# A change to a kernel

A Trainium2 kernel in raw Bass. Each change is traced through the code before it is run; then its result is given, and at the end why.

## The inputs

The reference program's inputs, by name, type and shape:

~~~text
L0_attn_x: float32 [8, 512, 256]
L0_attn_wq: float32 [64, 256]
L0_attn_wk: float32 [64, 256]
L0_attn_wv: float32 [64, 256]
L0_attn_wo: float32 [256, 64]
L0_ffn_gate_w: float32 [8, 256]
L0_ffn_wg: float32 [8, 256, 352]
L0_ffn_wu: float32 [8, 256, 352]
L0_ffn_wd: float32 [8, 352, 256]
L0_ffn_swg: float32 [256, 704]
L0_ffn_swu: float32 [256, 704]
L0_ffn_swd: float32 [704, 256]
L1_attn_Wq: float32 [256, 256]
L1_attn_bq: float32 [256]
L1_attn_Wk: float32 [256, 256]
L1_attn_bk: float32 [256]
L1_attn_Wv: float32 [256, 256]
L1_attn_bv: float32 [256]
L1_attn_Wp: float32 [256, 256]
L1_attn_bp: float32 [256]
L1_ffn_W1: float32 [8, 256, 1024]
L1_ffn_W2: float32 [8, 1024, 256]
L1_ffn_Wg: float32 [256, 8]
L1_ffn_bg: float32 [8]
~~~

## The kernel

This version passes the check below. Parts that the changes do not touch are left out, as marked.

~~~python
import itertools
from contextlib import ExitStack
import concourse.bass as bass
from concourse import mybir
F32 = mybir.dt.float32
F32R = mybir.dt.float32r
BF16 = mybir.dt.bfloat16
I32 = mybir.dt.int32
ALU = mybir.AluOpType
ACT = mybir.ActivationFunctionType
AX = mybir.AxisListType
P = 128
B, N, E = 8, 512, 256
TPB = N // P
# ... lines 15 to 20 stand in the diff
SI = 704
# ... lines 22 to 25 left out
G = 4
# ... lines 27 to 34 left out
SC = [P] * 5 + [SI - 5 * P]
# ... lines 36 to 42 stand in the diff
NU = B * NG
# ... lines 44 to 50 left out
LIST_N = [end - first for first, end in zip(LIST_FIRST, LIST_END)]
# ... lines 52 to 72 left out
def due(step, k):
    return [b for b in range(B) if BEGIN[b] + k == step]
def chunk(step, k):
    n = step - LEAD - k
    return [divmod(n, NC)] if 0 <= n < NC * BM else []
# ... lines 78 to 101 left out
    return max(i - 1, 0) * P, min(i + 2, TPB) * P
# ... lines 103 to 109 stand in the diff
        for first, norm in ((36, 3), (-15, 2)):
            for b, _ in batch(step, first):
# ... lines 112 to 117 stand in the diff
        def sb(name, shape, dt=F32):
# ... lines 119 to 125 stand in the diff
        def over(name, word, shape, dt):
# ... lines 127 to 132 left out
        work = sb("work", [P, 8192])
        ident = sb("ident", [P, P])
        before = sb("before", [P, P])
# ... lines 136 to 142 stand in the diff
        b_p = sb("b_p", [P, E])
        stats = sb("stats", [P, 2 * TPB, 6])
        mv = sb("mv", [P, NT, 2])
        veps = sb("veps", [P, NT])
        rstd = sb("rstd", [P, NT])
        less = sb("less", [P, NT])
        shift = sb("shift", [P, NT])
# ... lines 150 to 156 left out
        top_w = sb("top_w", [P, 2, NT])
# ... lines 158 to 167 left out
        psum = ctx.enter_context(nc.psum_tensor("psum", [P, 8, 512], F32))
        def carve(t, at, *shape):
            n = 1
            for s in shape:
                n *= s
            v = t[:, at:at + n]
            names = "abcd"[:len(shape)]
            if len(shape) > 1:
                v = v.rearrange(f"p ({' '.join(names)}) -> p {' '.join(names)}",
                                **{k: s for k, s in zip(names, shape)})
            return v
        wu0 = carve(arena, 0, NX, EC, 2 * INTER)
        wd0 = carve(arena, 11264, NX, DC, E)
        sgu = carve(arena, 17408, EC, 2, (NC - 1) * P)
# ... lines 182 to 191 stand in the diff
        first_got = carve(arena, 11840, 2 * TPB, E)
        v32 = carve(arena, 9792, 2, TPB, H, 2 * DH)
# ... lines 194 to 204 left out
        sc1, eq1, cand1 = (carve(arena, 15168 + TPB * NX * i, TPB, NX) for i in range(3))
# ... lines 206 to 216 left out
        which = carve(work, 4512 + NB1 * NX, NB1)
# ... lines 218 to 222 left out
        xn = carve(work, 0, 2, TPB, E)
# ... lines 224 to 230 stand in the diff
        y0 = carve(work, 5376, 3, E)
        hsil = carve(work, 6144, 2, INTER)
# ... lines 233 to 240 left out
        x_in = a["x"].rearrange("b (t p) c -> p b t c", p=P)
        out_rows = out.rearrange("b n c -> (b n) c")
        heads = lambda v: v.rearrange("p (h d) -> p h d", d=DH)
        scale = (3.0 / D0) ** 0.5
# ... lines 245 to 250 stand in the diff
        normed_kept = [sem(f"normed_kept{i}") for i in range(2)]
        tokens_kept = [sem(f"tokens_kept{b}") for b in range(B)]
        xrow_got = [sem(f"xrow_got{i}") for i in range(4)]
        rows_got = [sem(f"rows_got{i}") for i in range(3)]
        result_kept = [sem(f"result_kept{i}") for i in range(3)]
        qk_placed = [sem(f"qk_placed{i}") for i in range(SLOTS)]
        strips_kept = [sem(f"strips_kept{i}") for i in range(2)]
        gathered = [sem(f"gathered{i}") for i in range(2 * TPB)]
        out_kept = [sem(f"out_kept{i}") for i in range(3)]
        bank_full = [sem(f"bank_full{i}") for i in range(8)]
# ... lines 261 to 274 left out
        (pads_zeroed, key_pads_made, pads_made, moe_added, bias_added, v_made, hi_made, lo_made, maxima_placed,
         mx_made, maxima_made, p_exped, p_masked, less_made, shift_made, oT_made, rec_made, o_made, oT2_act, oT2_dve, proj_added) = (
            sem(n) for n in (
# ... lines 278 to 280 left out
        aTs_read, pieces_read, count_made, masks_zeroed, token_step = (
            sem(n) for n in ("aTs_read", "pieces_read", "count_made", "masks_zeroed", "token_step"))
        block = ctx.enter_context(nc.Block())
        done, bank_of, in_bank = {}, {}, {}
        fills = [0] * 8
# ... lines 286 to 297 stand in the diff
                return en_made, k[0] + 1
# ... lines 299 to 306 stand in the diff
            if kind == "y":
# ... lines 308 to 353 left out
        def fill(e, key, bk):
            if bk in in_bank:
                e.wait_ge(*emptied(*in_bank[bk]))
            fills[bk] += 1
            in_bank[bk], bank_of[key], done[key] = key, bk, (bank_full[bk], fills[bk])
        turns = {}
        def next_of(ring):
            n = turns.get(ring, 0)
            turns[ring] = n + 1
            return ring[n % len(ring)]
# ... lines 364 to 368 left out
        def a_ring(s):
            return (6, 7) if s >= LEAD else (6, 7, 0, 1, 2, 3, 4, 5)
# ... lines 371 to 380 left out
            return pT_slots[(u * TPB + j) % 5]
# ... lines 382 to 393 stand in the diff
                e.wait_ge(normed_kept[n % 2], 16 * len(before_it))
# ... lines 395 to 402 left out
        hot_b = [carve(work, INVERT_AT + 4 * CH * P // 2 + i * HOT_B, HOT_B).bitcast(BF16)
# ... lines 404 to 449 stand in the diff
            m.then_inc(bank_full[bk], 1)
        def pe_fold(e, b, ring):
# ... lines 452 to 475 stand in the diff
                bk = pair[0]
                fill(e, ("up", b, c, 1), bk)
# ... lines 478 to 481 left out
                m.then_inc(bank_full[bk], 1)
# ... lines 483 to 510 left out
        def pe_piece(e, n, ring):
# ... lines 512 to 515 left out
            last = TOP[0] * NT // CH - 1
# ... lines 517 to 521 left out
            if n == last:
                m.then_inc(bank_full[bk], 1)
# ... lines 524 to 553 stand in the diff
                if n >= 0:
# ... lines 555 to 656 left out
        def pe_values(e, u, ring):
# ... lines 658 to 667 left out
            m.then_inc(bank_full[bk], 1)
        def pe_out_rows(e, u, ring):
# ... lines 670 to 672 left out
            for t in range(TPB):
# ... lines 674 to 684 stand in the diff
            bk = bank_of["qk", b, c, i]
            n0 = (1 - i) * E + c * P
            m = e.matmul(psum[:, bk, :], w_qkv[:, k, n0:n0 + P], xnT[:, xs, k, :], start=(k == 0), stop=(k == EC - 1))
# ... lines 688 to 694 stand in the diff
                m = e.matmul(psum[:, bk, 0:E], xnT[:, xs, k, t * P:(t + 1) * P], w_qkv[:, k, 2 * E:3 * E],
                             start=(k == 0), stop=(k == EC - 1))
            m.then_inc(bank_full[bk], 1)
# ... lines 698 to 757 left out
        def pe_attention(e):
            for s in range(FIRST_STEP, LAST_STEP):
                ring = m_ring(s)
                for half in range(2):
# ... lines 762 to 775 left out
                    else:
# ... lines 777 to 780 left out
                        for b, t in v_due(s):
# ... lines 782 to 788 stand in the diff
# ... lines 789 to 808 left out
        def _(e):
# ... lines 810 to 812 left out
# ... lines 813 to 874 stand in the diff
# ... lines 875 to 879 left out
        def act_turned_rows(e, l, b, xsT):
            if b >= 2:
                e.wait_ge(*done["up0" if l == 0 else "up1", b - 2, 1])
            e.wait_ge(*done["rows", l, b])
# ... lines 884 to 896 left out
        def act_attention(e):
# ... lines 898 to 900 left out
            for s in range(FIRST_STEP, LAST_STEP):
# ... lines 902 to 907 left out
# ... lines 908 to 914 stand in the diff
                    e.wait_ge(*done["values", u])
                    e.activation(oT, psum[:, bank_of["values", u], :], ACT.Copy).then_inc(oT_made, 1)
# ... lines 917 to 920 left out
                for b, _ in batch(s, 28):
                    if b > 0:
                        e.wait_ge(*done["residual", b - 1, 1])
                    e.wait_ge(*done["project", b, 0])
                    e.activation(oT2[:, 0, :], psum[:, bank_of["project", b, 0], :], ACT.Copy).then_inc(oT2_act, 1)
# ... lines 926 to 933 left out
# ... lines 934 to 948 stand in the diff
            w = window(j)[1] - window(j)[0]
            if half == 0 and u == 0 and j == 0:
# ... lines 951 to 954 left out
            for i in range(2):
# ... lines 956 to 960 left out
                elif i == 1:
                    e.activation(pT(u, j)[:, hd - 1:hd + 1, 0:w], psum[:, bk, :].rearrange("p (h n) -> p h n", h=2), ACT.Exp,
                                 scale=1.0 / E ** 0.5).then_inc(p_exped, 1)
# ... lines 964 to 970 left out
        def act_high(e, b, c, i):
# ... lines 972 to 976 left out
            e.activation(hi[:, i, :], psum[:, bank_of["qk", b, c, i], :], ACT.Identity,
                         bias=b_qk[:, i, c:c + 1]).then_inc(hi_made, 1)
# ... lines 979 to 985 left out
        def _(e):
# ... lines 987 to 990 left out
# ... lines 991 to 997 stand in the diff
            e.wait_ge(stats_made, n_stats[0])
            for t in ts:
# ... lines 1000 to 1002 left out
            s = slice(b * TPB, (b + 1) * TPB)
            if norm >= 2:
# ... lines 1005 to 1030 stand in the diff
            e.wait_ge(rows_made, 1)
# ... lines 1032 to 1035 left out
            e.tensor_scalar(blk_first[:, :], blk_no[:, 0:NT], float(P), None, ALU.mult)
# ... lines 1037 to 1088 stand in the diff
                b3, c3 = divmod(n - 3, NC)
                if c3 == NC - 1:
                    e.wait_ge(*done["y", b3, 1])
                else:
                    e.wait_ge(aTs_read, b3 * (NC - 1) + c3 + 1)
            e.wait_ge(sil_made, n + 1)
            e.wait_ge(*done["up", b, c, 1])
            e.tensor_tensor(aT_s[0:w, n % 3, :], sil[0:w, n % 2, :], psum[0:w, bank_of["up", b, c, 1], :],
                            ALU.mult).then_inc(aTs_made, 1)
        def dve_shared_add(e, b, banks):
# ... lines 1099 to 1107 stand in the diff
            top, nblk, at = TOP[0], NBLK0, ROUTE_AT
# ... lines 1109 to 1212 left out
            yield
# ... lines 1214 to 1220 stand in the diff
                e.tensor_scalar(ints[0], slot_of[:, j, :], P - 1, None, ALU.bitwise_and)
# ... lines 1222 to 1226 left out
                for q in range(NT // CH):
                    n = j * (NT // CH) + q
                    s = n % 4
                    ts = slice(q * CH, (q + 1) * CH)
# ... lines 1231 to 1271 left out
        def dve_pick(e, b):
            wide = lambda v: v.rearrange("p (t o) -> p t o", o=1).broadcast_to([P, TPB, NX])
# ... lines 1274 to 1281 stand in the diff
            yield from dve_link(e, e.tensor_reduce(best, sc1, AX.X, ALU.max))
            yield from dve_link(e, e.tensor_tensor(eq1, sc1, wide(best), ALU.is_equal))
# ... lines 1284 to 1289 left out
            e.tensor_tensor_scan(sums.rearrange("p x t -> p (x t)"), restart1, chosen.rearrange("p x t -> p (x t)"), 0.0, ALU.mult, ALU.add).then_inc(picked, 1)
# ... lines 1291 to 1397 left out
        def dve_attention(e):
# ... lines 1399 to 1403 left out
            for s in range(FIRST_STEP, LAST_STEP):
# ... lines 1405 to 1414 left out
                for b, _ in batch(s, 29):
# ... lines 1416 to 1418 left out
                    e.tensor_copy(oT2[:, 1, :], psum[:, bank_of["project", b, 1], :]).then_inc(oT2_dve, 1)
# ... lines 1420 to 1425 left out
                for b, t in v_due(s - 1):
# ... lines 1427 to 1438 stand in the diff
                    for hd in (2, 3):
# ... lines 1440 to 1469 left out
        def dve_add_fetched(e, t, j):
            src, got, n = got_slot(t, j)
            if j == 0:
                e.wait_ge(s_added, t // TPB + 1)
# ... lines 1474 to 1480 stand in the diff
                e.wait_ge(pads_made, 1)
# ... lines 1482 to 1513 left out
        def dve_out_rows(e, u):
# ... lines 1515 to 1523 left out
            e.tensor_tensor(o[:, :, G * DH * g:G * DH * (g + 1)].rearrange("p t (h d) -> p t h d", h=G), v[:, :, :, 0:DH],
                            rec.rearrange("p t (h i) -> p t h i", i=1).broadcast_to([P, TPB, G, DH]),
                            ALU.mult).then_inc(o_made, 1)
        def dve_residual(e, b, half):
# ... lines 1528 to 1535 stand in the diff
            dve_experts0(e)
# ... lines 1537 to 1555 left out
        def pool_scale(e, norm, b):
# ... lines 1557 to 1559 left out
            if norm >= 2:
                e.wait_ge(less_made, norm_number(norm, b) + 1)
                e.wait_ge(rstd_made, NORM[norm, b] + 1)
                e.tensor_tensor(shift[:, s], less[:, s], rstd[:, s], ALU.mult).then_inc(shift_made, 1)
        def pool_rows(e, l, b, xs, n=NT * P):
            if b >= 3:
                e.wait_ge(*done["rows", l, b - 3])
# ... lines 1567 to 1569 left out
        def pool_experts0(e):
            e.wait_ge(tokens_made, 1)
# ... lines 1572 to 1578 stand in the diff
                    e.wait_ge(rows_got[b % 3], 16 * (b // 3 + 1))
                    pool_key_pads(e, b // 4 - 1)
        def pool_fetch(e, t, j):
            dst, got, _ = got_slot(t, j)
# ... lines 1583 to 1589 left out
            e.indirect_dma_start(out=dst, out_offset=None, in_=results,
                                 in_offset=bass.IndirectOffsetOnAxis(ap=slot_of[:, j, t:t + 1], axis=0)
                                 ).then_inc(got, 16)
        def pool_key_pads(e, i):
# ... lines 1594 to 1600 stand in the diff
            e.wait_ge(pads_zeroed, i + 1)
            e.affine_select(out=ones_at[:, 0::2, :], in_=ones_at[:, 0::2, :].bitcast(F32), compare_op=ALU.is_ge, fill=0.0, base=1,
                            pattern=[[0, G // 2], [0, N]], channel_multiplier=-1)
            e.affine_select(out=ones_at[:, 1::2, :], in_=ones_at[:, 1::2, :].bitcast(F32), compare_op=ALU.is_ge, fill=0.0, base=-2,
                            pattern=[[0, G // 2], [0, N]], channel_multiplier=1).then_inc(key_pads_made, 1)
# ... lines 1606 to 1610 left out
        def pool_attention(e):
# ... lines 1612 to 1621 stand in the diff
                    w = window(j)[1] - window(j)[0]
# ... lines 1623 to 1626 left out
                    if j < TPB - 1:
                        m = e.affine_select(out=pT(u, j)[:, :, w - P:w], in_=pT(u, j)[:, :, w - P:w], compare_op=ALU.is_ge,
                                            fill=0.0, base=0, pattern=[[0, G], [-1, P]], channel_multiplier=1)
# ... lines 1630 to 1711 left out
        def sp_second_weights(e, k):
# ... lines 1713 to 1717 left out
            e.dma_start(w2_now[k % 2].rearrange("p c n -> p (c n)"),
# ... lines 1719 to 1725 stand in the diff
                e.dma_start(sgu[:, :, i, :], cols[:, :, 0:at]).then_inc(sh_loaded, 16)
# ... lines 1727 to 1735 left out
                            a["wd"][:, c * P:c * P + IC[c], :].rearrange("x p n -> p x n")).then_inc(wd0_loaded, 16)
# ... lines 1737 to 1743 stand in the diff
        def _(e):
# ... lines 1745 to 1768 left out
def kernel(**inputs):
# ... lines 1770 to 1772 left out
# ... lines 1773 to 1782 stand in the diff
        "bqkT": np.concatenate([g["L1_attn_bk"], g["L1_attn_bq"]]).reshape(-1, P).T, "bv": g["L1_attn_bv"],
# ... lines 1784 to 1794 left out
~~~

## The check

Each version is built for the chip and then run in the instruction-level simulator with its race detector on. The run must end, and the outputs must be finite and agree with the reference within bounds. A version can fail by a data race, a semaphore race, a deadlock, NaN or inf, wrong values, a read of memory that it has not written, or a refusal by the build. The simulator fills memory that was never written with NaN and refuses most reads of bytes that still belong to an earlier tile.

## Change 1, to the kernel above

~~~diff
--- before.py
+++ after.py
@@ -15,6 +15,8 @@
 NT = B * TPB
 EC = E // P
 D0 = 64
+XW = E + 8
+KVG, WA = 2 * D0 + 8, 3 * D0 + 8
 NX = 8
 TOP = (2, 1)
 INTER = 352
@@ -36,7 +38,7 @@
 NC = len(SC)
 HC = HID // P
 CH = 4
-BEGIN, LEAD, LAST_STAGE = (0, 1, 2, 4, 6, 8, 10, 12), 10, 10
+BEGIN, LEAD, LAST_STAGE = (0, 1, 2, 4, 6, 8, 10, 12), 8, 7
 BM = B - 2
 MIX_STEPS = LEAD + NC * BM + 2
 ROUTED_AT = BEGIN[-1] + LAST_STAGE + 1
@@ -103,7 +105,7 @@
 def norm_numbers():
     number = {}
     for step in range(MIX_STEPS):
-        for k, norm in ((7, 1), (0, 0)):
+        for k, norm in ((5, 1), (0, 0)):
             for b in due(step, k):
                 number[norm, b] = len(number)
     for step in range(FIRST_STEP, LAST_STEP):
@@ -112,6 +114,7 @@
                 number[norm, b] = len(number)
     return number
 NORM = norm_numbers()
+TURNED = {k: n for n, k in enumerate(k for k in NORM if k[0])}
 def build(nc, a, out):
     ctx = ExitStack()
     with ctx:
@@ -119,7 +122,7 @@
             return ctx.enter_context(nc.sbuf_tensor(name, shape, dt))
         def sem(name):
             return ctx.enter_context(nc.semaphore(name))
-        X = sb("X", [P, NT, E])
+        X = sb("X", [P, NT, XW])
         ARENA = 32768
         arena_at = nc.sbuf_base
         arena = sb("arena", [P, ARENA])
@@ -136,7 +139,7 @@
         ones = sb("ones", [P, P])
         mask = sb("mask", [P, 3 * P], BF16)
         logits = sb("logits", [P, NT, NX])
-        w_gate = sb("w_gate", [P, 2, EC, NX])
+        w_gate = sb("w_gate", [P, EC, NX])
         b_gate = sb("b_gate", [P, NX])
         b_qk = sb("b_qk", [P, 2, EC])
         b_v = sb("b_v", [P, E])
@@ -182,10 +185,12 @@
         sgu_last = carve(arena, 17408 + EC * 2 * (NC - 1) * P, EC, 2 * SC[NC - 1])
         sdn = carve(arena, 20224, NC, E)
         xnT_all = carve(arena, 21760, B, EC, N)
-        w_kv = carve(arena, 29952, EC, 2 * D0)
-        w_q = carve(arena, 30208, EC, D0)
-        w_o = arena[0:D0, 30336:30336 + E]
-        en_sb = carve(arena, 30592, 2, D0)
+        w_raw = carve(work, 2048, EC, WA)
+        w_c = carve(work, 2448, EC, WA)
+        wo_raw = carve(work, 2848, EC, D0)
+        w_o = work[0:D0, 2976:2976 + XW]
+        en_sb = carve(work, 3240, 2, 2, D0)
+        ew_sb = carve(work, 3496, 2, XW)
         qT_sb = carve(arena, 30720, 4, N)
         w_qkv = carve(arena, 30720, EC, 3 * E)
         w_p = carve(arena, 30720 + 1536, EC, E)
@@ -224,7 +229,6 @@
         xnT = carve(work, 2048, 2, EC, N)
         kv_sb = carve(work, 4096, 2, TPB, 2 * D0)
         sil = carve(work, 5120, 2, N)
-        ew_sb = carve(work, 6144, 2, E)
         aT_s = carve(work, 6656, 3, N)
         xs0 = carve(work, 4096, 3, E)
         xsT0 = carve(work, 3072, 2, E)
@@ -245,6 +249,8 @@
         ident_made, iota_made, rows_made, consts_made = (
             sem(n) for n in ("ident_made", "iota_made", "rows_made", "consts_made"))
         x_loaded = [sem(f"x_loaded{b}") for b in range(B)]
+        xT_loaded = [sem(f"xT_loaded{b}") for b in range(B)]
+        centred, wo_made = (sem(n) for n in ("centred", "wo_made"))
         wa_loaded, bias_loaded, wu0_loaded, wd0_loaded, sh_loaded, wc_loaded = (
             sem(n) for n in ("wa_loaded", "bias_loaded", "wu0_loaded", "wd0_loaded", "sh_loaded", "wc_loaded"))
         w1_got, w2_got = ([sem(f"{n}_got{i}") for i in range(2)] for n in ("w1", "w2"))
@@ -286,12 +292,15 @@
         def emptied(kind, *k):
             if kind == "turn":
                 norm, b, c = k
-                return (xnT_act, xnT_dve)[c], NORM[norm, b] + 1
+                return (xnT_act, xnT_dve)[c], TURNED[norm, b] + 1
             if kind == "gate":
-                l, b = k
-                return (logits_made, scored)[l], b + 1
+                return scored, k[0] + 1
+            if kind == "centre":
+                return centred, 1
+            if kind == "gate_out":
+                return wo_made, 1
             if kind == "kv":
-                return kv_made, k[0] + 1
+                return kv_made, 2 * k[0] + k[1] + 1
             if kind == "q0":
                 return q_made, k[0] + 1
             if kind == "energy":
@@ -299,8 +308,7 @@
             if kind == "fold":
                 return ew_made, k[0] + 1
             if kind == "out":
-                b, h = k
-                return a_added, 2 * b + h + 1
+                return a_added, TPB * k[0] + k[1] + 1
             if kind == "up":
                 b, c, u = k
                 return (sil_made, aTs_made)[u], b * NC + c + 1
@@ -382,12 +390,12 @@
         def s_ring(u):
             return (0, 1) if u == 0 else (0, 1, 2)
         def xn_slot(norm, b):
-            return NORM[norm, b] % 2
+            return TURNED[norm, b] % 2
         def norm_number(norm, b):
             return NORM[norm, b] - 2 * B
         def wait_stored(e, norm, b):
-            n = NORM[norm, b]
-            before_it = [k for k, m in NORM.items() if m < n and m % 2 == n % 2 and k[0] in (1, 3)]
+            n = TURNED[norm, b]
+            before_it = [k for k, m in TURNED.items() if m < n and m % 2 == n % 2 and k[0] in (1, 3)]
             if before_it and before_it[-1][0] == 3:
                 e.wait_ge(tokens_kept[before_it[-1][1]], 16 * 2)
             elif before_it:
@@ -404,46 +412,59 @@
                  .rearrange("p (t k b) -> p t k b", t=CH, k=3) for i in range(4)]
         def pe_turn_batch(e, norm, b, ring, halves=range(EC)):
             s = xn_slot(norm, b)
-            e.wait_ge(xn_made, NORM[norm, b] + 1)
+            e.wait_ge(xn_made, TURNED[norm, b] + 1)
             for c in halves:
                 bk = next_of(ring)
                 fill(e, ("turn", norm, b, c), bk)
                 for t in range(TPB):
                     m = e.transpose(psum[:, bk, t * P:(t + 1) * P], xn[:, s, t, c * P:(c + 1) * P], ident[:, :])
                 m.then_inc(bank_full[bk], 1)
-        def pe_gate(e, l, b, src, norm, ring):
-            e.wait_ge(xnT_act, NORM[norm, b] + 1)
-            e.wait_ge(xnT_dve, NORM[norm, b] + 1)
+        def pe_gate(e, b, src, ring):
+            e.wait_ge(xnT_act, TURNED[3, b] + 1)
+            e.wait_ge(xnT_dve, TURNED[3, b] + 1)
             bk = next_of(ring)
-            fill(e, ("gate", l, b), bk)
+            fill(e, ("gate", b), bk)
             for t in range(TPB):
                 for c in range(EC):
-                    m = e.matmul(psum[:, bk, t * NX:(t + 1) * NX], src[:, c, t * P:(t + 1) * P], w_gate[:, l, c, :],
+                    m = e.matmul(psum[:, bk, t * NX:(t + 1) * NX], src[:, c, t * P:(t + 1) * P], w_gate[:, c, :],
                                  start=(c == 0), stop=(c == EC - 1))
             m.then_inc(bank_full[bk], 1)
+        def pe_centre(e, ring):
+            bk = next_of(ring)
+            fill(e, ("centre",), bk)
+            e.wait_ge(masks_zeroed, 1)
+            e.wait_ge(wa_loaded, 16 * 4)
+            for c in range(EC):
+                m = e.matmul(psum[:, bk, 0:WA], ones[:, :], w_raw[:, c, :], start=(c == 0), stop=(c == EC - 1))
+            m.then_inc(bank_full[bk], 1)
+            bk = next_of(ring)
+            fill(e, ("gate_out",), bk)
+            e.wait_ge(centred, 1)
+            for c in range(EC):
+                m = e.matmul(psum[0:D0, bk, 0:NX], wo_raw[:, c, :], w_c[:, c, 2 * D0:KVG],
+                             start=(c == 0), stop=(c == EC - 1))
+            m.then_inc(bank_full[bk], 1)
         def pe_qkv0(e, b, ring):
-            n = NORM[0, b]
-            xs = b % 2
-            e.wait_ge(xnT_act, n + 1)
-            e.wait_ge(xnT_dve, n + 1)
-            if b == 0:
-                e.wait_ge(wa_loaded, 16 * 5)
-            bk = next_of(ring)
-            fill(e, ("kv", b), bk)
-            for t in range(TPB):
-                for c in range(EC):
-                    m = e.matmul(psum[:, bk, t * P:(t + 1) * P], xnT[:, xs, c, t * P:(t + 1) * P], w_kv[:, c, :],
-                                 start=(c == 0), stop=(c == EC - 1))
-            m.then_inc(bank_full[bk], 1)
+            e.wait_ge(xT_loaded[b], 16)
+            for h in range(TPB // 2):
+                bk = next_of(ring)
+                fill(e, ("kv", b, h), bk)
+                for u in range(2):
+                    t = 2 * h + u
+                    for c in range(EC):
+                        m = e.matmul(psum[:, bk, u * KVG:(u + 1) * KVG], xnT_all[:, b, c, t * P:(t + 1) * P],
+                                     w_c[:, c, 0:KVG], start=(c == 0), stop=(c == EC - 1))
+                m.then_inc(bank_full[bk], 1)
             bk = next_of(ring)
             fill(e, ("q0", b), bk)
             for c in range(EC):
-                m = e.matmul(psum[0:D0, bk, :], w_q[:, c, :], xnT[:, xs, c, :], start=(c == 0), stop=(c == EC - 1))
+                m = e.matmul(psum[D0 * c:D0 * (c + 1), bk, :], w_c[:, c, KVG:WA], xnT_all[:, b, c, :],
+                             start=True, stop=True)
             m.then_inc(bank_full[bk], 1)
         def pe_energy(e, b, ring):
             bk = next_of(ring)
             fill(e, ("energy", b), bk)
-            e.wait_ge(kv_made, b + 1)
+            e.wait_ge(kv_made, 2 * (b + 1))
             for t in range(TPB):
                 m = e.matmul(psum[0:D0, bk, 0:D0], kv_sb[:, b % 2, t, D0:2 * D0], kv_sb[:, b % 2, t, 0:D0],
                              start=(t == 0), stop=(t == TPB - 1))
@@ -452,24 +473,24 @@
             bk = next_of(ring)
             fill(e, ("fold", b), bk)
             e.wait_ge(en_made, b + 1)
-            e.matmul(psum[0:D0, bk, 0:E], en_sb[0:D0, b % 2, :], w_o, start=True, stop=True).then_inc(bank_full[bk], 1)
-        def pe_out0(e, b, ring):
-            e.wait_ge(ew_made, b + 1)
-            e.wait_ge(q_made, b + 1)
-            for h in range(TPB // 2):
+            if b == 0:
+                e.wait_ge(wo_made, 1)
+            e.matmul(psum[:, bk, 0:XW], en_sb[0:D0, b % 2, :, :].rearrange("p r d -> p (r d)"), w_o, start=True, stop=True).then_inc(bank_full[bk], 1)
+        def pe_out0(e, b, tiles, ring):
+            if tiles[0] == 0:
+                e.wait_ge(ew_made, b + 1)
+                e.wait_ge(q_made, b + 1)
+            for t in tiles:
                 bk = next_of(ring)
-                fill(e, ("out", b, h), bk)
-                for u in range(2):
-                    t = 2 * h + u
-                    m = e.matmul(psum[:, bk, u * E:(u + 1) * E], qT_sb[0:D0, b % 4, t * P:(t + 1) * P],
-                                 ew_sb[0:D0, b % 2, :], start=True, stop=True)
-                m.then_inc(bank_full[bk], 1)
+                fill(e, ("out", b, t), bk)
+                e.matmul(psum[:, bk, 0:XW], qT_sb[:, b % 4, t * P:(t + 1) * P], ew_sb[:, b % 2, :],
+                         start=True, stop=True).then_inc(bank_full[bk], 1)
         def pe_shared_up(e, b, c, ring, halves=range(2)):
             w = SC[c]
             pair = next_of(ring)
             if c == 0 and halves[0] == 0:
-                e.wait_ge(xnT_act, NORM[1, b] + 1)
-                e.wait_ge(xnT_dve, NORM[1, b] + 1)
+                e.wait_ge(xnT_act, TURNED[1, b] + 1)
+                e.wait_ge(xnT_dve, TURNED[1, b] + 1)
                 if b == 0:
                     e.wait_ge(sh_loaded, 16 * 6)
             if c == NC - 1:
@@ -524,30 +545,29 @@
             else:
                 m.then_inc(pieces_read, 1)
         def pe_mix(e):
+            step0 = ROUTED_AT
+            pe_centre(e, a_ring(0))
             e.wait_ge(ident_made, 2)
-            step0 = ROUTED_AT
             for s in range(MIX_STEPS):
                 ring = a_ring(s)
                 for b, c in chunk(s, 2):
                     if (b, c) == (BM - 1, NC - 1):
                         pe_turn_rows(e, 0, 0, xs0, next_of(T_RING))
                     pe_shared_down(e, b, c, Y_BANKS)
-                for b in due(s, 10):
-                    pe_gate(e, 0, b, xnT_all[:, b, :, :], 1, ring)
-                for b in due(s, 9):
+                for b in due(s, 7):
                     pe_turn_batch(e, 1, b, ring)
-                for b in due(s, 6):
-                    pe_out0(e, b, ring)
-                for b in due(s, 5):
+                for b in due(s, 4):
+                    pe_out0(e, b, (0, 1), ring)
+                for b in due(s, 3):
                     pe_fold(e, b, ring)
-                for b in due(s, 4):
+                for b in due(s, 2):
                     pe_energy(e, b, ring)
-                for b in due(s, 3):
+                for b in due(s, 1):
                     pe_qkv0(e, b, ring)
-                for b in due(s, 2):
-                    pe_turn_batch(e, 0, b, ring)
                 for b, c in chunk(s, 0):
                     pe_shared_up(e, b, c, H_RING)
+                for b in due(s, 4):
+                    pe_out0(e, b, (2, 3), ring)
                 if s == step0 + COUNTS_STEP:
                     pe_counts(e, ring)
                 n = s - step0 - PIECES_STEP
@@ -674,11 +694,11 @@
                 m = e.transpose(psum[:, bk, t * P:(t + 1) * P], oT[:, t * P:(t + 1) * P], ident[:, :])
             m.then_inc(bank_full[bk], 1)
         def pe_qk(e, b, c, i, k, ring):
-            xs = NORM[2, b] % 2
+            xs = TURNED[2, b] % 2
             if k == 0:
                 if c == 0 and i == 0:
-                    e.wait_ge(xnT_act, NORM[2, b] + 1)
-                    e.wait_ge(xnT_dve, NORM[2, b] + 1)
+                    e.wait_ge(xnT_act, TURNED[2, b] + 1)
+                    e.wait_ge(xnT_dve, TURNED[2, b] + 1)
                     if b == 0:
                         e.wait_ge(wc_loaded, 16 * 2)
                 fill(e, ("qk", b, c, i), next_of(ring))
@@ -688,7 +708,7 @@
             if k == EC - 1:
                 m.then_inc(bank_full[bk], 1)
         def pe_v(e, b, t, ring):
-            xs = NORM[2, b] % 2
+            xs = TURNED[2, b] % 2
             bk = next_of(ring)
             fill(e, ("v", b, t), bk)
             for k in range(EC):
@@ -782,7 +802,7 @@
                             pe_v(e, b, t, ring)
                         for b in range(B):
                             if s == GATE_AT[b]:
-                                pe_gate(e, 1, b, xnT[:, NORM[3, b] % 2, :, :], 3, ring)
+                                pe_gate(e, b, xnT[:, TURNED[3, b] % 2, :, :], ring)
                             if s == RANKS_AT[b]:
                                 pe_ranks(e, b, ring)
                         for i in range(3):
@@ -813,62 +833,68 @@
         def keep_normed(e, l, b):
             norm = (1, 3)[l]
             s = xn_slot(norm, b)
-            e.wait_ge(xn_made, NORM[norm, b] + 1)
+            e.wait_ge(xn_made, TURNED[norm, b] + 1)
             e.dma_start(normed[l].rearrange("(b t p) c -> p b t c", p=P, t=TPB)[:, b, :, :],
                         xn[:, s, :, :]).then_inc(tokens_kept[b] if l else normed_kept[s], 16)
         def keep_residual(e, b):
             e.wait_ge(proj_added, 2 * (b + 1))
             e.dma_start(resid.rearrange("(b t p) c -> p b t c", p=P, t=TPB)[:, b, :, :],
-                        X[:, b * TPB:(b + 1) * TPB, :]).then_inc(tokens_kept[b], 16)
+                        X[:, b * TPB:(b + 1) * TPB, 0:E]).then_inc(tokens_kept[b], 16)
         def act_turned(e, norm, b, dst):
             e.wait_ge(*done["turn", norm, b, 0])
             e.activation(dst, psum[:, bank_of["turn", norm, b, 0], :], ACT.Copy).then_inc(xnT_act, 1)
         def xnT_free(e, norm, b):
-            before_it = [k for k, n in NORM.items() if n == NORM[norm, b] - 2]
-            if norm == 0 and b >= 2:
-                e.wait_ge(*done["q0", b - 2])
+            before_it = [k for k, n in TURNED.items() if n == TURNED[norm, b] - 2]
             if norm in (2, 3) and before_it[0][0] == 2:
                 e.wait_ge(*done["v", before_it[0][1], TPB - 1])
                 e.wait_ge(*done["qk", before_it[0][1], EC - 1, 1])
             if norm in (2, 3) and before_it[0][0] == 3:
-                e.wait_ge(*done["gate", 1, before_it[0][1]])
+                e.wait_ge(*done["gate", before_it[0][1]])
         def act_mix(e):
-            e.dma_start(w_kv, a["wkvT"].rearrange("(c p) n -> p c n", p=P)).then_inc(wa_loaded, 16)
-            e.dma_start(w_q, a["wqT"].rearrange("(c p) n -> p c n", p=P)).then_inc(wa_loaded, 16)
-            e.dma_start(w_o, a["woT"]).then_inc(wa_loaded, 16)
-            for l, n in enumerate(("gate0T", "gate1")):
-                e.dma_start(w_gate[:, l, :, :], a[n].rearrange("(c p) n -> p c n", p=P)).then_inc(wa_loaded, 16)
+            e.dma_start(w_raw, a["waT"].rearrange("(c p) n -> p c n", p=P)).then_inc(wa_loaded, 16)
+            e.dma_start(wo_raw, a["wo"].rearrange("(c p) n -> p c n", p=P)).then_inc(wa_loaded, 16)
+            e.dma_start(w_o[:, 0:E], a["woT"]).then_inc(wa_loaded, 16)
+            e.dma_start(w_gate[:, :, :], a["gate1"].rearrange("(c p) n -> p c n", p=P)).then_inc(wa_loaded, 16)
             for dst, n, w in ((b_v, "bv", E), (b_p, "bp", E), (b_gate, "bg", NX)):
                 e.dma_start(dst[:, :], a[n].rearrange("(o n) -> o n", o=1).broadcast_to([P, w])).then_inc(bias_loaded, 16)
             e.dma_start(b_qk[:, :, :].rearrange("p i c -> p (i c)"), a["bqkT"]).then_inc(bias_loaded, 16)
             for s in range(MIX_STEPS):
-                for b in due(s, 9):
+                for b in due(s, 7):
                     act_turned(e, 1, b, xnT_all[:, b, 0, :])
-                for b in due(s, 5):
+                for b in due(s, 3):
                     if b >= 2:
-                        e.wait_ge(*done["out", b - 2, 1])
+                        e.wait_ge(*done["out", b - 2, TPB - 1])
                     e.wait_ge(*done["fold", b])
-                    e.activation(ew_sb[0:D0, b % 2, :], psum[0:D0, bank_of["fold", b], 0:E], ACT.Copy,
+                    e.activation(ew_sb[:, b % 2, :], psum[:, bank_of["fold", b], 0:XW], ACT.Copy,
                                  scale=scale).then_inc(ew_made, 1)
-                for b in due(s, 4):
+                for b in due(s, 2):
                     if b >= 2:
                         e.wait_ge(*done["fold", b - 2])
                     e.wait_ge(*done["energy", b])
-                    e.activation(en_sb[0:D0, b % 2, :], psum[0:D0, bank_of["energy", b], 0:D0],
-                                 ACT.Copy).then_inc(en_made, 1)
-                for b in due(s, 3):
-                    if b >= 2:
-                        e.wait_ge(*done["energy", b - 2])
-                    e.wait_ge(*done["kv", b])
-                    e.activation(kv_sb[:, b % 2, :, :], psum[:, bank_of["kv", b], :], ACT.Copy).then_inc(kv_made, 1)
-                for b in due(s, 2):
-                    xnT_free(e, 0, b)
-                    act_turned(e, 0, b, xnT[:, b % 2, 0, :])
+                    e.activation(en_sb[0:D0, b % 2, :, :],
+                                 psum[0:D0, bank_of["energy", b], 0:D0].rearrange("p (r d) -> p r d", r=1)
+                                 .broadcast_to([D0, 2, D0]), ACT.Copy).then_inc(en_made, 1)
+                for b in due(s, 1):
+                    act_kv(e, b)
                 for b, c in chunk(s, 0):
                     act_silu(e, b, c)
                 if s == ROUTED_AT:
                     e.wait_ge(route_step, 2)
                     e.activation(route_tiles["sc"], route_tiles["lg"], ACT.Exp).then_inc(exp_made, 1)
+        def act_kv(e, b):
+            e.wait_ge(rstd_made, NORM[0, b] + 1)
+            e.wait_ge(x_loaded[b], 16)
+            if b >= 2:
+                e.wait_ge(*done["energy", b - 2])
+            for h in range(TPB // 2):
+                e.wait_ge(*done["kv", b, h])
+                got = psum[:, bank_of["kv", b, h], 0:2 * KVG].rearrange("p (u n) -> p u n", u=2)
+                t0 = b * TPB + 2 * h
+                e.activation(X[:, t0:t0 + 2, E:XW], got[:, :, 2 * D0:KVG], ACT.Copy)
+                for u in range(2):
+                    m = e.activation(kv_sb[:, b % 2, 2 * h + u, :], got[:, u, 0:2 * D0], ACT.Copy,
+                                     scale=rstd[:, t0 + u:t0 + u + 1])
+                m.then_inc(kv_made, 1)
         def act_silu(e, b, c):
             n = b * NC + c
             if n >= 2:
@@ -908,7 +934,7 @@
                 for norm, first in ((2, TURN_AT[0]), (3, TURN_AT[1])):
                     for b, _ in batch(s, first):
                         xnT_free(e, norm, b)
-                        act_turned(e, norm, b, xnT[:, NORM[norm, b] % 2, 0, :])
+                        act_turned(e, norm, b, xnT[:, TURNED[norm, b] % 2, 0, :])
                 for u, _ in unit(s, VALUES_AT + 1, 1):
                     if u > 0:
                         e.wait_ge(*done["o", u - 1])
@@ -934,15 +960,15 @@
                 for b, c in later(s):
                     act_silu(e, b, c)
         def act_norm(e, norm, b, tiles):
-            n, s = NORM[norm, b], xn_slot(norm, b)
+            n, s = TURNED[norm, b], xn_slot(norm, b)
             if tiles[0] == 0:
                 e.wait_ge(shift_made, norm_number(norm, b) + 1)
-                last = [k for k, m in NORM.items() if m == n - 2][0]
+                last = [k for k, m in TURNED.items() if m == n - 2][0]
                 e.wait_ge(*done["turn", *last, EC - 1])
                 wait_stored(e, norm, b)
             for t in tiles:
                 i = b * TPB + t
-                m = e.activation(xn[:, s, t, :], X[:, i, :], ACT.Identity, bias=shift[:, i:i + 1], scale=rstd[:, i:i + 1])
+                m = e.activation(xn[:, s, t, :], X[:, i, 0:E], ACT.Identity, bias=shift[:, i:i + 1], scale=rstd[:, i:i + 1])
             if tiles[-1] == TPB - 1:
                 m.then_inc(xn_made, 1)
         def act_exp(e, u, j, half):
@@ -991,7 +1017,7 @@
         def dve_stats(e, t):
             n = n_stats[0]
             n_stats[0] += 1
-            e.bn_stats(stats[:, t % (2 * TPB), :], X[:, t, :]).then_inc(stats_made, 1)
+            e.bn_stats(stats[:, t % (2 * TPB), :], X[:, t, 0:E]).then_inc(stats_made, 1)
         def dve_scale(e, norm, b):
             ts = range(b * TPB, (b + 1) * TPB)
             n = NORM[norm, b]
@@ -1005,26 +1031,34 @@
                 e.tensor_scalar(less[:, s], mv[:, s, 0], -1.0, None, ALU.mult).then_inc(less_made, 1)
             e.tensor_scalar(veps[:, s], mv[:, s, 1], EPS, None, ALU.add).then_inc(veps_made, 1)
         def dve_norm(e, norm, b, tiles):
-            n, s = NORM[norm, b], xn_slot(norm, b)
+            n, s = TURNED[norm, b], xn_slot(norm, b)
             if tiles[0] == 0:
                 e.wait_ge(rstd_made, n + 1)
                 if n >= 2:
-                    last = [k for k, m in NORM.items() if m == n - 2][0]
+                    last = [k for k, m in TURNED.items() if m == n - 2][0]
                     e.wait_ge(*done["turn", *last, EC - 1])
                 wait_stored(e, norm, b)
             for t in tiles:
                 i = b * TPB + t
-                m = e.tensor_scalar(xn[:, s, t, :], X[:, i, :], mv[:, i, 0:1], rstd[:, i:i + 1], ALU.subtract, ALU.mult)
+                m = e.tensor_scalar(xn[:, s, t, :], X[:, i, 0:E], mv[:, i, 0:1], rstd[:, i:i + 1], ALU.subtract, ALU.mult)
             if tiles[-1] == TPB - 1:
                 m.then_inc(xn_made, 1)
         def dve_turned(e, norm, b, dst):
             e.wait_ge(*done["turn", norm, b, 1])
             e.tensor_copy(dst, psum[:, bank_of["turn", norm, b, 1], :]).then_inc(xnT_dve, 1)
         def dve_gate(e, b):
-            e.wait_ge(*done["gate", 0, b])
-            e.tensor_copy(logits[:, b * TPB:(b + 1) * TPB, :],
-                          psum[:, bank_of["gate", 0, b], 0:TPB * NX].rearrange("p (t x) -> p t x", x=NX)
-                          ).then_inc(logits_made, 1)
+            ts = slice(b * TPB, (b + 1) * TPB)
+            e.tensor_tensor(logits[:, ts, :], X[:, ts, E:XW],
+                            rstd[:, ts].rearrange("p (t o) -> p t o", o=1).broadcast_to([P, TPB, NX]),
+                            ALU.mult).then_inc(logits_made, 1)
+        def dve_centre(e):
+            e.wait_ge(wa_loaded, 16 * 4)
+            e.wait_ge(*done["centre",])
+            e.scalar_tensor_tensor(w_c, psum[:, bank_of["centre",], 0:WA].rearrange("p (c n) -> p c n", c=1)
+                                   .broadcast_to([P, EC, WA]), -1.0 / E, w_raw, ALU.mult, ALU.add).then_inc(centred, 1)
+        def dve_gate_out(e):
+            e.wait_ge(*done["gate_out",])
+            e.tensor_copy(w_o[:, E:XW], psum[0:D0, bank_of["gate_out",], 0:NX]).then_inc(wo_made, 1)
         def dve_consts(e):
             e.wait_ge(iota_made, 1)
             e.tensor_copy(count[:, :], iota_i[:, :]).then_inc(count_made, 1)
@@ -1037,52 +1071,55 @@
             e.tensor_scalar(descending[:, :], blk_no[:, 0:NX], -1.0, float(NX), ALU.mult, ALU.add).then_inc(consts_made, 1)
         def dve_mix(e):
             dve_consts(e)
+            dve_centre(e)
             finder = dve_find(e)
             for s in range(MIX_STEPS):
                 for b, c in chunk(s, 2):
                     if c == NC - 1:
                         dve_shared_add(e, b, Y_BANKS)
-                for b in due(s, 10):
+                for b in due(s, 7):
+                    dve_turned(e, 1, b, xnT_all[:, b, 1, :])
+                for b in due(s, 6):
+                    dve_norm(e, 1, b, range(TPB))
                     dve_gate(e, b)
-                for b in due(s, 9):
-                    dve_turned(e, 1, b, xnT_all[:, b, 1, :])
-                for b in due(s, 8):
-                    dve_norm(e, 1, b, range(TPB))
-                for b in due(s, 7):
-                    e.wait_ge(a_added, 2 * (b + 1))
+                for b in due(s, 4):
+                    dve_out0(e, b, (0, 1))
+                for b in due(s, 1):
+                    if b >= 4:
+                        e.wait_ge(*done["out", b - 4, TPB - 1])
+                    e.wait_ge(*done["q0", b])
+                    e.tensor_copy(qT_sb[:, b % 4, :], psum[:, bank_of["q0", b], :]).then_inc(q_made, 1)
+                for b, c in chunk(s, 0):
+                    dve_hidden(e, b, c)
+                for b in due(s, 4):
+                    dve_out0(e, b, (2, 3))
+                for b in due(s, 5):
+                    e.wait_ge(a_added, TPB * (b + 1))
                     for t in range(TPB):
                         dve_stats(e, b * TPB + t)
                     dve_scale(e, 1, b)
-                for b in due(s, 6):
-                    for h in range(TPB // 2):
-                        t0 = b * TPB + 2 * h
-                        e.wait_ge(*done["out", b, h])
-                        e.tensor_tensor(X[:, t0:t0 + 2, :], X[:, t0:t0 + 2, :],
-                                        psum[:, bank_of["out", b, h], :].rearrange("p (t c) -> p t c", t=2),
-                                        ALU.add).then_inc(a_added, 1)
-                for b in due(s, 3):
-                    if b >= 4:
-                        e.wait_ge(*done["out", b - 4, 1])
-                    e.wait_ge(*done["q0", b])
-                    e.tensor_copy(qT_sb[0:D0, b % 4, :], psum[0:D0, bank_of["q0", b], :]).then_inc(q_made, 1)
-                for b in due(s, 2):
-                    xnT_free(e, 0, b)
-                    dve_turned(e, 0, b, xnT[:, b % 2, 1, :])
-                for b, c in chunk(s, 0):
-                    dve_hidden(e, b, c)
-                for b in due(s, 1):
-                    dve_norm(e, 0, b, range(TPB))
                 for b in due(s, 0):
                     e.wait_ge(x_loaded[b], 16)
                     for t in range(TPB):
                         dve_stats(e, b * TPB + t)
                     dve_scale(e, 0, b)
+                if s == 1:
+                    dve_gate_out(e)
                 if s >= ROUTED_AT:
                     ends = any(c == NC - 1 for _, c in chunk(s, 1))
                     for _ in range(4 if s < ROUTED_AT + 12 else 1 if ends else 2):
                         next(finder, None)
             for _ in finder:
                 pass
+        def dve_out0(e, b, tiles):
+            if tiles[0] == 0:
+                e.wait_ge(rstd_made, NORM[0, b] + 1)
+                e.wait_ge(kv_made, 2 * (b + 1))
+            for t in tiles:
+                i = b * TPB + t
+                e.wait_ge(*done["out", b, t])
+                e.scalar_tensor_tensor(X[:, i, :], psum[:, bank_of["out", b, t], 0:XW], rstd[:, i:i + 1], X[:, i, :],
+                                       ALU.mult, ALU.add).then_inc(a_added, 1)
         def dve_hidden(e, b, c):
             n, w = b * NC + c, SC[c]
             if n >= 3:
@@ -1099,9 +1136,9 @@
             t0 = b * TPB
             for i in range(2):
                 e.wait_ge(*done["y", b, i])
-            rows = X[:, t0:t0 + TPB, :].rearrange("p (a t) c -> p a (t c)", a=2)
             for i in range(2):
-                m = e.tensor_tensor(rows[:, i, :], rows[:, i, :], psum[:, banks[i], :], ALU.add)
+                rows = X[:, t0 + 2 * i:t0 + 2 * i + 2, 0:E]
+                m = e.tensor_tensor(rows, rows, psum[:, banks[i], :].rearrange("p (t c) -> p t c", t=2), ALU.add)
             m.then_inc(s_added, 1)
         n_route = [0]
         def dve_route(e):
@@ -1214,7 +1251,7 @@
         def dve_invert(e):
             part = small[:, 0:4, :]
             for i in range(2):
-                e.wait_ge(normed_kept[i], 16 * sum(n % 2 == i for (m, _), n in NORM.items() if m == 1))
+                e.wait_ge(normed_kept[i], 16 * sum(n % 2 == i for (m, _), n in TURNED.items() if m == 1))
             for j in range(TOP[0]):
                 ints = [part[:, i, :].bitcast(I32) for i in range(2)]
                 e.wait_ge(route_step, SLOT_AT)
@@ -1274,8 +1311,8 @@
             each = lambda v: v.rearrange("p (o x) -> p o x", o=1).broadcast_to([P, TPB, NX])
             if b == 0:
                 e.wait_ge(bias_loaded, 16 * 4)
-            e.wait_ge(*done["gate", 1, b])
-            e.tensor_tensor(sc1, psum[:, bank_of["gate", 1, b], 0:TPB * NX].rearrange("p (t x) -> p t x", x=NX),
+            e.wait_ge(*done["gate", b])
+            e.tensor_tensor(sc1, psum[:, bank_of["gate", b], 0:TPB * NX].rearrange("p (t x) -> p t x", x=NX),
                             each(b_gate[:, :]), ALU.add).then_inc(scored, 1)
             yield
             e.wait_ge(scored, b + 1)
@@ -1427,12 +1464,12 @@
                     dve_v(e, b, t)
                 for b, _ in batch(s, TURN_AT[0] + 1):
                     xnT_free(e, 2, b)
-                    dve_turned(e, 2, b, xnT[:, NORM[2, b] % 2, 1, :])
+                    dve_turned(e, 2, b, xnT[:, TURNED[2, b] % 2, 1, :])
                 for b, half in residual_due(s - 1):
                     dve_residual(e, b, half)
                 for b, _ in batch(s, TURN_AT[1] + 1):
                     xnT_free(e, 3, b)
-                    dve_turned(e, 3, b, xnT[:, NORM[3, b] % 2, 1, :])
+                    dve_turned(e, 3, b, xnT[:, TURNED[3, b] % 2, 1, :])
                 for i, n in piece(s):
                     dve_list_piece(e, i, n)
                 for u, i in unit(s, 0, 4):
@@ -1474,7 +1511,7 @@
             else:
                 e.wait_ge(moe_added, 2 * t + 1)
             e.wait_ge(got, n)
-            e.scalar_tensor_tensor(X[:, t, :], src, top_w[:, j, t:t + 1], X[:, t, :], ALU.mult,
+            e.scalar_tensor_tensor(X[:, t, 0:E], src, top_w[:, j, t:t + 1], X[:, t, 0:E], ALU.mult,
                                    ALU.add).then_inc(moe_added, 1)
         def dve_v(e, b, t):
             if t == 0:
@@ -1528,8 +1565,9 @@
             t0 = b * TPB + 2 * half
             e.wait_ge(bias_added, b + 1)
             e.wait_ge(*done["residual", b, half])
-            e.tensor_tensor(X[:, t0:t0 + 2, :].rearrange("p t c -> p (t c)"), X[:, t0:t0 + 2, :].rearrange("p t c -> p (t c)"),
-                            psum[:, bank_of["residual", b, half], :], ALU.add).then_inc(proj_added, 1)
+            rows = X[:, t0:t0 + 2, 0:E]
+            e.tensor_tensor(rows, rows, psum[:, bank_of["residual", b, half], :].rearrange("p (t c) -> p t c", t=2),
+                            ALU.add).then_inc(proj_added, 1)
         @block.vector
         def _(e):
             dve_mix(e)
@@ -1572,7 +1610,7 @@
             for s in (B - 2, B - 1):
                 e.wait_ge(*done["energy", s])
             for i in range(2):
-                e.wait_ge(normed_kept[i], 16 * sum(n % 2 == i for (m, _), n in NORM.items() if m == 1))
+                e.wait_ge(normed_kept[i], 16 * sum(n % 2 == i for (m, _), n in TURNED.items() if m == 1))
             for b in range(NBLK0):
                 pool_rows(e, 0, b, xs0)
                 if b % 4 == 0 and 0 < b < 4 * SLOTS:
@@ -1594,7 +1632,7 @@
             if i == 0:
                 for k in range(2):
                     e.wait_ge(*done["y", BM - 1, k])
-                e.wait_ge(*done["gate", 0, B - 1])
+                e.wait_ge(*done["q0", B - 1])
             ones_at = kz[i][ROWS_S:ROWS_T, :, :]
             e.memset(kz[i][0:ROWS_S, :, :].bitcast(F32), 0.0)
             e.memset(ones_at.bitcast(F32), 1.0).then_inc(pads_zeroed, 1)
@@ -1612,10 +1650,10 @@
             for s in range(FIRST_STEP, LAST_STEP):
                 for b, _ in batch(s, -12):
                     t0 = b * TPB
-                    e.wait_ge(xn_made, NORM[2, b] + 1)
+                    e.wait_ge(xn_made, TURNED[2, b] + 1)
                     if b == 0:
                         e.wait_ge(bias_loaded, 16 * 4)
-                    e.tensor_tensor(X[:, t0:t0 + TPB, :], X[:, t0:t0 + TPB, :],
+                    e.tensor_tensor(X[:, t0:t0 + TPB, 0:E], X[:, t0:t0 + TPB, 0:E],
                                     b_p[:, :].rearrange("p (o c) -> p o c", o=1).broadcast_to([P, TPB, E]),
                                     ALU.add).then_inc(bias_added, 1)
                 for u, j in unit(s, AGAIN_AT, 4):
@@ -1719,7 +1757,8 @@
                         a["w2"][bass.ds(x, 1), :, :].rearrange("x p n -> p (x n)")).then_inc(w2_got[k % 2], 16)
         def sp_mix(e):
             for b in range(B):
-                e.dma_start(X[:, b * TPB:(b + 1) * TPB, :], x_in[:, b, :, :]).then_inc(x_loaded[b], 16)
+                e.dma_start(X[:, b * TPB:(b + 1) * TPB, 0:E], x_in[:, b, :, :]).then_inc(x_loaded[b], 16)
+                e.dma_start(xnT_all[:, b, :, :], a["xT"][:, b, :, :]).then_inc(xT_loaded[b], 16)
             for i, n in enumerate(("swg", "swu")):
                 w, at = SC[NC - 1], (NC - 1) * P
                 cols = a[n].rearrange("(c p) n -> p c n", p=P)
@@ -1737,7 +1776,7 @@
             for b in range(B):
                 keep_normed(e, 0, b)
             for b in range(B - 4, B):
-                e.wait_ge(*done["out", b, 1])
+                e.wait_ge(*done["out", b, TPB - 1])
             e.dma_start(w_qkv, a["wqkvT"].rearrange("(c p) n -> p c n", p=P)).then_inc(wc_loaded, 16)
             e.dma_start(w_p, a["wpT"].rearrange("(c p) n -> p c n", p=P)).then_inc(wc_loaded, 16)
         @block.sync
@@ -1773,10 +1812,9 @@
     g = {k: np.asarray(v) for k, v in inputs.items()}
     arrays = {
         "x": g["L0_attn_x"],
-        "wkvT": np.concatenate([g["L0_attn_wk"], g["L0_attn_wv"]]).T,
-        "wqT": g["L0_attn_wq"].T,
-        "woT": g["L0_attn_wo"].T,
-        "gate0T": g["L0_ffn_gate_w"].T,
+        "xT": g["L0_attn_x"].transpose(2, 0, 1).reshape(EC, P, B, N).transpose(1, 2, 0, 3),
+        "waT": np.concatenate([g["L0_attn_wk"], g["L0_attn_wv"], g["L0_ffn_gate_w"], g["L0_attn_wq"]]).T,
+        "wo": g["L0_attn_wo"], "woT": g["L0_attn_wo"].T,
         "wg": g["L0_ffn_wg"], "wu": g["L0_ffn_wu"], "wd": g["L0_ffn_wd"],
         "swg": g["L0_ffn_swg"], "swu": g["L0_ffn_swu"], "swd": g["L0_ffn_swd"],
         "wqkvT": np.concatenate([g["L1_attn_Wq"], g["L1_attn_Wk"], g["L1_attn_Wv"]]).T,
~~~

### Trace

Step 1. The hunks in order.
- Constants: `XW = 264`, `KVG = 136`, `WA = 200`. `LEAD` goes 10→8 and `LAST_STAGE` 10→7.
- `norm_numbers` places norm 1 at stage 5. A new `TURNED` numbers only the keys of `NORM` with `k[0]` nonzero.
- `X` widens by 8 columns, and `w_gate` loses a layer.
- Weights for layer 0 move from arena to `work` 2048..4024 (`w_raw`, `w_c`, `wo_raw`, `w_o`, `en_sb`, `ew_sb`).
- New semaphores: `xT_loaded`, `centred`, `wo_made`. The `emptied` table is re-keyed.
- PE: `pe_centre` is new; `pe_qkv0`, `pe_fold` and `pe_out0` are rewritten; norm 0 is no longer transposed.
- ACT: `act_kv` is new, and norm-0 turns go. `act_norm` indexes `TURNED`.
- DVE: `dve_norm` indexes `TURNED`; `dve_gate`, `dve_centre`, `dve_gate_out` and `dve_out0` are new or rewritten; stages are reordered.
- Pool and SP: waits are re-keyed, and `xT` loads go into `xnT_all`. The host arrays change.

Step 2. Layout in `work`. `w_raw` is 2048..2448, `w_c` 2448..2848, `wo_raw` 2848..2976, `w_o` 2976..3240, `en_sb` 3240..3496 (2·2·64 = 256), `ew_sb` 3496..4024 (2·264 = 528). The pieces are disjoint and end below `kv_sb` at 4096. `xnT` (2048..4096) has no norm-0 writer left. `xsT0` (3072..3584) overlaps `w_o`, but the first turn of rows is at step 8+36−1+2 = 45, while the last `pe_out0` is at step 12+4 = 16. Clean.

Step 3. Startup on PE and DVE. `pe_centre` takes banks 6 and 7 of `(6, 7, 0, ...)`. It waits `masks_zeroed` and `wa_loaded` 64, and ACT issues exactly four DMAs on that semaphore. It then waits `centred`, which `dve_centre` raises after `done["centre",]`. Could DVE and PE wait on each other? `dve_gate_out` runs at the end of DVE step 1. DVE's earlier step-1 wait is for `q0` of batch 0, and PE reaches that after `gate_out` without needing `wo_made`. PE needs `wo_made` only in `pe_fold` at step 3, or when bank 7 refills there. Banks run centre 6, gate_out 7, kv 0 and 1, q0 2, energy 3, kv 4 and 5, q0 6, fold 7. No cycle.

Step 4. Operand legality. `psum[:, bk, 0:WA]` is 200 fp32 and kv is 272, both within one 512-column bank. The q0 matmuls for c = 0, 1 write partitions 0..63 and 64..127, which are separate quadrants, so each `start=True` clears only its own written bits. `scalar_tensor_tensor` in `dve_centre` takes one PSUM tensor and one SBUF tensor. `dve_out0` does likewise, with `rstd` as a per-partition scalar. The fold gives 128 output rows because `en_sb` is doubled, which fits `qT_sb` holding the two half-contractions in its 128 partitions. Allowed. The SBUF total cannot be formed from printed lines; `X` grows 1 KiB.

Step 5. `act_kv` against `dve_out0`. ACT writes `X[:, t0:t0+2, E:XW]` and then raises `kv_made` on a later ACT instruction of the same half. `dve_out0` waits `kv_made` 2(b+1) and `rstd_made` `NORM[0, b] + 1` at tile 0. These counts are on `NORM`, as `rstd_made` is in `act_kv`. The first read of the gate columns is ordered.

Step 6. Numbers of `NORM` and `TURNED`. With `BEGIN` = 0,1,2,4,6,8,10,12 and (5,1) before (0,0): step 0 gives (0,0)=0, step 1 (0,1)=1, step 2 (0,2)=2, step 4 (0,3)=3, step 5 (1,0)=4, step 6 (1,1)=5 then (0,4)=6, step 7 (1,2)=7, step 8 (0,5)=8, step 9 (1,3)=9, up to step 17 (1,7)=15. `TURNED` drops norm 0, so (1,b) = b: (1,0)=0, (1,1)=1, (1,7)=7.
`xn_made` and the xnT counters rise only for turned norms, so `TURNED` fits them. `rstd_made` still rises for norm 0 too, since `act_kv` waits `NORM[0, b] + 1` on it.

Step 7. Which waits on `rstd_made` were re-keyed? `dve_norm` now has `n, s = TURNED[norm, b], xn_slot(norm, b)`, followed by the unchanged `e.wait_ge(rstd_made, n + 1)`. For (1,0) that waits for 1, where the fifth rstd (NORM 4, value 5) is the one needed. Value 1 was reached by norm 0 of batch 0, and DVE already waited on it in `dve_out0` at step 4. For (1,1) the wait is 2 against a needed 6; for (1,7) it is 8 against 16. The wait holds nothing.

Step 8. Does another wait on DVE cover it? DVE ends step 5 with `dve_stats` and `dve_scale(e, 1, 0)`, whose last instruction is `veps ... .then_inc(veps_made, 1)`. That writes `veps`, not `rstd`.
Step 5 has no stage-0 batch, as 5 is not in `BEGIN`. In step 6 there is no `chunk` (s < 8), and no b with BEGIN+7 = 6. Next is `dve_norm(e, 1, 0, range(TPB))`. There n = 0, so the `n >= 2` branch is skipped, and `wait_stored` finds no earlier key, so it waits on nothing. The first `tensor_scalar` then reads `mv[:, 0, 0:1]` and `rstd[:, 0:1]` directly behind the `veps` instruction.

Step 9. Who writes `rstd[:, 0:4]` for norm 1? The line lies in the parts left out. `dve_scale` as printed ends at `veps`, and `pool_scale` itself waits `rstd_made` at `NORM[norm, b] + 1`, as do ACT and DVE elsewhere. The write follows `veps_made` and is signalled by `rstd_made`, so it comes after the `veps` instruction at the earliest. DVE's read has no wait that follows it. The Trainium skill's architecture page says engines run in parallel and synchronize only through semaphores, so nothing orders that write against the read.
Were the write on DVE, the vector page's warning that the DRAIN does not make a same-engine read-after-write safe would leave it open too. `mv`, freshly written on DVE and formerly covered through `rstd_made`, loses its cover as well.

Step 10. Consequence in values. A stale read would take norm 0's rstd, which is finite, so numbers would also be wrong. `dve_gate` directly after reads `rstd[:, ts]` too, with no wait of its own, so the gate logits share the unordered access. The detector sees conflicting accesses on the first trip, before outputs are compared.

Step 11. Remaining places. `act_norm` waits on `shift_made` through `norm_number`, still on `NORM`, and that follows `rstd_made`. `keep_normed` and `dve_invert` count normed stores over `TURNED`; four of eight fall on each parity, matching `xn_slot`. `sp_mix` waits `out` for the last four batches before `w_qkv` overwrites `qT_sb`. `pool_key_pads` waits `q0` of the last batch, after which `xnT_all` has no reader of the raw xT. These hold.

Step 12. Weighing. Layout, startup order and legality give no fault. One fault is certain on every schedule: the `rstd_made` wait in `dve_norm` counts in `TURNED` while the semaphore counts in `NORM`, leaving the read of `rstd` for batch 0 of norm 1 unordered with its writer. Wrong values would follow but are met later. The forecast is a data race on `rstd`, at DVE step 6.

Verdict before the run: it fails with a data race (chance of passing: 4 in 100).

### Result

The version failed with a data race.

~~~text
RaceCondition: Single-core race (core 0)
WRITE(rstd) without proper synchronization with prior op READ(rstd) which is DVE instruction #66, but this WRITE is only synchronized with DVE instructions through #65.
Prior Instruction I-14843 : DVE TensorScalarPtr wait:S[rstd_made]>=1 out=[dt.float32@work_set:[[8192, 128], [1, 256]]] in=[dt.float32@X_set:[[8448, 128], [1, 256]], dt.float32@mv_set:[[64, 128], [1, 1]], dt.float32@rstd_set:[[32, 128], [1, 1]]] op0=AluOpType.subtract reverse0=False op1=AluOpType.mult reverse1=False apply_transpose=False is_tensor_scalar_addr=False is_scalar_tensor_tensor=False is_tensor_tensor_scan=False negate_second_output=False 
Current Instruction I-19467 :  PL TensorTensor wait:S[veps_made]>=5 out=[dt.float32@rstd_set:[[32, 128], [1, 4]]] in=[dt.float32@veps_set:[[32, 128], [1, 4]], dt.float32@minus_half_set:[[32, 128], [1, 4]]] op=AluOpType.pow  update:S[rstd_made]++1
~~~

## Trying a fix

Step 7 found this fault. The READ, I-14843, is the first `tensor_scalar` of `dve_norm`, waiting `rstd_made` >= 1 (`TURNED` 0, plus 1). The WRITE, I-19467, is the Pool power after `veps_made` >= 5, which is `NORM[1, 0] + 1`. The read must wait for that fifth `rstd_made`.

~~~diff
--- before.py
+++ after.py
@@ -1034,5 +1034,5 @@
             n, s = TURNED[norm, b], xn_slot(norm, b)
             if tiles[0] == 0:
-                e.wait_ge(rstd_made, n + 1)
+                e.wait_ge(rstd_made, NORM[norm, b] + 1)
                 if n >= 2:
                     last = [k for k, m in TURNED.items() if m == n - 2][0]
~~~

The wait becomes 5 for batch 0 and 16 for batch 7 of norm 1, matching the other printed waits on `rstd_made`. It also covers `mv` and the read in `dve_gate` behind it. Pool needs only `veps_made`, raised one DVE step earlier, so no cycle shows. `TURNED` rightly stays for the slot and the turn of `n - 2`. The remaining risk is a later fault that the early stop hid, in reused `work` columns or left-out lines. Chance of passing: 77 in 100.

The patched version passed the check.

The passing run confirms that this wait was the only fault the check met; the patched version was not run on a chip. The patch cures it: the first `tensor_scalar` of `dve_norm` for each batch of norm 1 now waits for its own Pool write. It gives up no part of the change, and no other printed wait needs the same mending. "Pool needs only `veps_made`" rests partly on left-out Pool lines, though the message shows that wait.

## Why change 1 failed

The rule is in the code and the message: a read of what another engine writes must be ordered after the write that it is meant to see, by a wait on that write's count or through other waits. The kernel before the change was safe because `n` came from `NORM` in `dve_norm`, so `n + 1` matched the semaphore. A chip could read a stale `rstd`: the Trainium skill's architecture page calls unsynced concurrent access to the same memory a real hazard. No wrong value was observed there, as no version was run on a chip.

The trace in hindsight. The forecast was right. Three side remarks, in steps 1, 5 and 9, are false; the forecast did not rest on them. Step 1 lists `ew_sb` among what moves from the arena, but it already stood in `work`, at 6144. Step 5's "These counts are on `NORM`" fits only `rstd_made`, since `kv_made` counts two halves a batch. Step 7 decided it, and its numbers recount correctly; step 8 rightly found no cover between `veps` and the read. Step 9 left the writer of `rstd` open, as its line is left out; the message settles it as Pool. Its remark that `mv` "loses its cover" is false: the `veps` instruction already reads `mv` earlier on DVE in the patched version, so whatever orders that read also stands before `dve_norm`, and the message reports the race on `rstd` alone, with `mv` only among the operands of the read. The `dve_gate` read named in step 10 follows `dve_norm` on DVE, so in the patched version the repaired wait stands before it. Because the patched version passed with one line changed, the checker accepts the layout, startup order and operands of steps 2 to 5.

To carry over. When a change renumbers some users of a shared index, match each wait to the numbering that its semaphore's increments follow: here `xn_made` moved to `TURNED` while `rstd_made` still counted in `NORM`.
